# A change to a kernel

A Trainium2 kernel in Tile for eight cores. Each change is traced through the code before it is run; then its result is given, and at the end why.

## The inputs

From the reference program:

~~~python
kernel_name = 'mk_flamingo_gated_d1_seqx_r8_79acd5'
~~~

The reference program's inputs, by name, type and shape, before any split over the cores:

~~~text
x: bfloat16 [2, 512, 128]
ctx_1024: bfloat16 [2, 154, 128]
g_xattn: bfloat16 [1]
g_ffn: bfloat16 [1]
L0_xattn_Wq: bfloat16 [128, 128]
L0_xattn_Wk: bfloat16 [128, 128]
L0_xattn_Wv: bfloat16 [128, 128]
L0_xattn_Wo: bfloat16 [128, 128]
L0_ffn_Wr: bfloat16 [128, 8]
L0_ffn_W1: bfloat16 [8, 128, 512]
L0_ffn_b1: bfloat16 [8, 512]
L0_ffn_W2: bfloat16 [8, 512, 128]
L0_ffn_b2: bfloat16 [8, 128]
~~~

## The kernel

This version passes the check below.

~~~python
import numpy as np
import ml_dtypes
import concourse.bass as bass
import concourse.tile as tile
from concourse import mybir
BF = mybir.dt.bfloat16
HF = mybir.dt.float16
F32 = mybir.dt.float32
U32 = mybir.dt.uint32
U16 = mybir.dt.uint16
ACTF = mybir.ActivationFunctionType
ALU = mybir.AluOpType
AX = mybir.AxisListType
NEG = -1.0e30
BIG = 1.0e38
GROUPS = [list(range(8))]
def input_shard_spec():
    return {
        "x": ("core_a", ("core_b", "hbm"), None),
        "ctx_1024": ("core_a", None, None),
    }
def _key_order():
    return np.array([2 * p + s for s in range(2) for p in range(77)])
def _token_order():
    return np.array([8 * p + 4 * h + t for h in range(2) for p in range(16) for t in range(4)])
def _static_table():
    t = np.zeros((128, 525), np.float32)
    eye = np.eye(128, dtype=np.float32)
    t[:, 0:128] = -eye
    t[:, 128:256] = eye
    t[:, 256:384] = eye - 1.0 / 128.0
    tok = _token_order()
    t[:, 384:512] = tok[:, None] <= tok[None, :]
    for j in range(4):
        t[26 * j:26 * j + 26, 512 + j] = 1.0
    t[:, 516:524] = np.arange(8, dtype=np.float32)[None, :]
    root = np.sqrt(128.0 * 1e-5)
    t[:, 524] = root
    for row in (0, 1):
        col = t[:, 524].astype(ml_dtypes.bfloat16).astype(np.float64)
        t[:, 524] = col
        t[row, 524] += 128.0 * (root - col.mean())
    return t.astype(ml_dtypes.bfloat16)
def _core_table():
    order = _key_order()
    out = np.zeros((8, 128, 538), np.float32)
    for core in range(8):
        q = 128 * (core % 4) + np.arange(128)
        ok = order[None, :] <= q[:, None]
        m = np.where(ok, 0.0, NEG)
        out[core, :, 0:154] = m
        out[core, :, 154:282] = m[:, :128].T
        out[core, :, 282:410] = np.where(ok, BIG, 0.0)[:, :128].T
        out[core, 0:8, 410:538] = (np.arange(8) < core)[:, None]
    return out.astype(ml_dtypes.bfloat16)
def kernel(tc, ins, outs):
    nc = tc.nc
    out = outs[0]
    ET = mybir.EngineType
    stat_d = nc.inline_tensor(_static_table(), name="stat_tab")
    core_d = nc.inline_tensor(_core_table(), name="core_tab")
    with tc.sbuf_pool(name="sb", bufs=1) as sb, tc.psum_pool(name="ps", bufs=1) as ps:
        cnts = sb.tile([128, 16], BF, name="cnts")
        every = [sb.tile([128, 4, 128], BF, name="every%d" % h) for h in range(2)]
        with tc.manual_schedule(engines={ET.PE, ET.DVE, ET.Activation, ET.SP, ET.Pool}):
            _body(tc, ins, out, sb, ps, stat_d, core_d, cnts, every)
def _body(tc, ins, out, sb, ps, stat_d, core_d, cnts, every):
    nc = tc.nc
    pe, dve, act, pool = nc.tensor, nc.vector, nc.scalar, nc.gpsimd
    x_in = ins["x"]
    ctx_in = ins["ctx_1024"]
    Wq, Wk, Wv, Wo = (ins["L0_xattn_" + n] for n in ("Wq", "Wk", "Wv", "Wo"))
    Wr, W1, b1, W2, b2 = (ins["L0_ffn_" + n] for n in ("Wr", "W1", "b1", "W2", "b2"))
    def sbt(shape, dt, name):
        return sb.tile(shape, dt, name=name)
    home = dict(ctxT_p=0, wkT_p=1, xcT_p=2, wqT_p=3, xT_p=7, rb1_p=5, kT_p=0, qr_p=1, s_p0=2, s_p1=3, s_p2=4,
                wvT_p=1, mix=1, t_p0=6, t_p1=5, t_p2=7, t_p3=6, t_p4=5, t_p5=0, t_p6=2, wo2_p=3,
                oA_p=7, oB_p=4, oT_p=6, xr_p=5, cnt_p=0, x1c_p=0, warm=7)
    for e, b in ((0, 2), (2, 3), (3, 7), (4, 4), (5, 6), (6, 1), (1, 5), (7, 0)):
        home["h_p%d" % e] = b
    def pst(shape, name, dt=F32, bank=None):
        bank = home[name] if bank is None else bank
        return ps.tile(shape, dt, name=name, tag="bank%d" % bank)
    def by_half(t):
        return t[:].rearrange("c (h p t) -> c p h t", h=2, p=16)
    def in_order(t):
        return t[:].rearrange("c (p h t) -> c p h t", h=2, p=16)
    x_sb = sbt([128, 128], BF, "x_sb")
    ctx_sb = sbt([77, 2, 128], BF, "ctx_sb")
    wq_sb = sbt([128, 128], BF, "wq_sb")
    wk_sb = sbt([128, 128], BF, "wk_sb")
    wv_sb = sbt([128, 128], BF, "wv_sb")
    wo_sb = sbt([128, 128], BF, "wo_sb")
    wr_sb = sbt([128, 8], BF, "wr_sb")
    w1_sb = sbt([128, 8, 512], BF, "w1_sb")
    w2_sb = sbt([128, 8, 4, 128], BF, "w2_sb")
    b1_sb = sbt([128, 8, 4], BF, "b1_sb")
    b2_sb = sbt([128, 128], BF, "b2_sb")
    g_sb = sbt([128, 2], BF, "g_sb")
    stat = sbt([128, 525], BF, "stat")
    core = sbt([128, 538], BF, "core")
    negI = stat[:, 0:128]
    eyecen = stat[:, 128:384]
    cen = stat[:, 256:384]
    triu = stat[:, 384:512]
    jmask = stat[0:104, 512:516]
    iota8 = stat[:, 516:524]
    epscol = stat[:, 524:525]
    maskq = core[:, 0:154]
    maskqr = core[:, 128:154]
    maskm = core[:, 154:282]
    maskmin = core[:, 282:410]
    gate = core[:, 410:538]
    act.preload_act_table(ACTF.Exp)
    pool.dma_start(out=ctx_sb[:], in_=ctx_in[0].rearrange("(p s) c -> p s c", s=2))
    nc.sync.dma_start(out=x_sb[:], in_=x_in[0])
    nc.sync.dma_start(out=wk_sb[:], in_=Wk[:, :])
    pid = act.partition_id()
    act.dma_start(out=core[:], in_=core_d[bass.ds(pid, 1), :, :].rearrange("a p f -> (a p) f"))
    nc.sync.dma_start(out=wq_sb[:], in_=Wq[:, :])
    nc.sync.dma_start(out=wv_sb[:], in_=Wv[:, :])
    nc.sync.dma_start(out=stat[:], in_=stat_d[:, :])
    nc.sync.dma_start(out=wo_sb[:], in_=Wo[:, :])
    nc.sync.dma_start(out=wr_sb[:], in_=Wr[:, :])
    nc.sync.dma_start(out=g_sb[:, 0:1], in_=ins["g_xattn"][0:1].unsqueeze(0).to_broadcast([128, 1]))
    nc.sync.dma_start(out=g_sb[:, 1:2], in_=ins["g_ffn"][0:1].unsqueeze(0).to_broadcast([128, 1]))
    nc.sync.dma_start(out=w1_sb[:], in_=W1.rearrange("e d f -> d e f"))
    nc.sync.dma_start(out=b1_sb[:], in_=b1.rearrange("e (p c) -> p e c", c=4))
    zero = sbt([128, 512], BF, "zero")
    dve.memset(zero[:].bitcast(F32), 0.0)
    st1 = sbt([128, 9], F32, "st1")
    dve.memset(st1[:, 6:8], 0.0)
    dve.memset(st1[:, 8:9], 128.0 * 1e-5)
    ident = sbt([128, 128], BF, "ident")
    pool.affine_select(out=ident[:], in_=zero[:, 0:128], compare_op=ALU.not_equal, fill=1.0, base=0,
                       pattern=[[-1, 128]], channel_multiplier=1)
    mhalf = sbt([128, 1], F32, "mhalf")
    pool.memset(mhalf[:], -0.5)
    hm0 = sbt([128, 16], F32, "hm0")
    pool.memset(hm0[:], 1.0)
    hm1 = sbt([128, 16], F32, "hm1")
    pool.affine_select(out=hm1[:], in_=hm0[:], compare_op=ALU.is_ge, fill=0.0, base=0,
                       pattern=[[-8, 16]], channel_multiplier=1)
    hm = sbt([128, 16], F32, "hm")
    pool.affine_select(out=hm[:], in_=hm1[:], compare_op=ALU.is_ge, fill=0.0, base=7,
                       pattern=[[8, 16]], channel_multiplier=-1)
    hd = sbt([128, 8], F32, "hd")
    pool.tensor_tensor(out=hd[:, 0:2], in0=hm[:, 8:10], in1=hm[:, 0:2], op=ALU.subtract)
    pool.tensor_copy(hd[:, 2:3], hm[:, 10:11])
    pool.tensor_tensor(out=hd[:, 3:8], in0=hm[:, 11:16], in1=hm[:, 2:7], op=ALU.subtract)
    krem = sbt([128, 4, 128], HF, "krem")
    pool.memset(krem[:, :, 104:128], 0.0)
    mxr = sbt([128, 4, 128], BF, "mxr")
    pool.memset(mxr[:, :, 104:128], 0.0)
    ones = sbt([128, 128], BF, "ones")
    dve.memset(ones[:], 1.0)
    inv = sbt([128, 128], BF, "inv")
    dve.memset(inv[:], 1.0 / 128.0)
    vaug = sbt([128, 16, 9], HF, "vaug")
    dve.memset(vaug[:, :, 8:9], 1.0)
    vrem = sbt([104, 16, 9], HF, "vrem")
    dve.memset(cnts[:], 0.0)
    qhi = sbt([128, 128], HF, "qhi")
    dve.memset(qhi[0:64, :], 0.0)
    wtb = sbt([128, 128], BF, "wtb")
    dve.memset(wtb[:], 0.0)
    dve.memset(b2_sb[:], 0.0)
    nc.sync.dma_start(out=b2_sb[0:16, :], in_=b2[:, :].unsqueeze(0).to_broadcast([2, 8, 128]))
    nc.sync.dma_start(out=w2_sb[:], in_=W2.rearrange("e (p c) d -> p e c d", c=4))
    warm = pst([128, 512], "warm")
    def fill(n, cols=512):
        for _ in range(n):
            pe.matmul(warm[:, 0:cols], zero[:, 0:128], zero[:, 0:cols], start=True, stop=True)
    s2 = pst([128, 3, 154], "s_p2")
    pe.matmul(s2[:], zero[:, 0:128], zero[:, 0:462].rearrange("p (h k) -> p h k", h=3), start=True, stop=False,
              skip_group_check=True)
    fill(3)
    fill(1, 256)
    fill(1, 64)
    dve.bn_stats(st1[:, 0:6], x_sb[:])
    mv1 = sbt([128, 2], F32, "mv1")
    dve.bn_aggr(mv1[:], st1[:])
    rstd1 = sbt([128, 1], HF, "rstd1")
    pool.tensor_tensor(out=rstd1[:], in0=mv1[:, 1:2], in1=mhalf[:], op=ALU.pow)
    xcen = sbt([128, 128], BF, "xcen")
    dve.tensor_scalar(out=xcen[:], in0=x_sb[:], scalar1=mv1[:, 0:1], scalar2=None, op0=ALU.subtract)
    wkT_p = pst([128, 128], "wkT_p", BF)
    pe.transpose(wkT_p[:], wk_sb[:], ident[:])
    wkT = sbt([128, 128], BF, "wkT")
    act.copy(wkT[:], wkT_p[:])
    ctxT_p = pst([128, 2, 78], "ctxT_p", BF)
    for s in range(2):
        pe.transpose(ctxT_p[:, s, 0:77], ctx_sb[:, s, :], ident[0:77, 0:77])
    ctxT = sbt([128, 154], BF, "ctxT")
    act.copy(ctxT[:].rearrange("p (s k) -> p s k", s=2), ctxT_p[:, :, 0:77])
    fill(1, 64)
    wqT_p = pst([128, 128], "wqT_p", BF)
    pe.transpose(wqT_p[:], wq_sb[:], ident[:])
    wqT = sbt([128, 128], BF, "wqT")
    act.copy(wqT[:], wqT_p[:])
    xcT_p = pst([128, 128], "xcT_p", BF)
    pe.transpose(xcT_p[:], xcen[:], ident[:])
    xcT = sbt([128, 128], BF, "xcT")
    dve.tensor_copy(xcT[:], xcT_p[:])
    rb1_p = pst([128, 128], "rb1_p")
    pe.matmul(rb1_p[:], rstd1[:].to_broadcast([128, 128]), ident[:], start=True, stop=True)
    rb1s = sbt([128, 128], F32, "rb1s")
    dve.tensor_copy(rb1s[:], rb1_p[:])
    kT_p = pst([128, 154], "kT_p")
    pe.matmul(kT_p[:], wkT[:], ctxT[:], start=True, stop=True)
    kT = sbt([128, 154], HF, "kT")
    act.copy(kT[:], kT_p[:])
    xT_p = pst([128, 128], "xT_p", BF)
    pe.transpose(xT_p[:], x_sb[:], ident[:])
    xT = sbt([128, 128], BF, "xT")
    dve.tensor_copy(by_half(xT), in_order(xT_p))
    hp = sbt([128, 8, 2], HF, "hp")
    pool.tensor_copy(hp[:], hm[:, 0:8].unsqueeze(2).to_broadcast([128, 8, 2]))
    ctxr = sbt([128, 4, 26], BF, "ctxr")
    pool.tensor_copy(ctxr[:], ctxT[:, 128:154].unsqueeze(1).to_broadcast([128, 4, 26]))
    jm = sbt([104, 16], F32, "jm")
    pool.affine_select(out=jm[:].rearrange("p (r j) -> p r j", r=4), in_=hm0[0:104, :].rearrange("p (r j) -> p r j", r=4),
                       compare_op=ALU.is_ge, fill=0.0, base=0, pattern=[[0, 4], [-26, 4]], channel_multiplier=1)
    pool.affine_select(out=vrem[:, :, 8:9].rearrange("p (r j) d -> p r (j d)", r=4),
                       in_=jm[:].rearrange("p (r j) -> p r j", r=4),
                       compare_op=ALU.is_ge, fill=0.0, base=25, pattern=[[0, 4], [26, 4]], channel_multiplier=-1)
    qr_p = pst([128, 128], "qr_p")
    pe.matmul(qr_p[:], wqT[:], xcT[:], start=True, stop=True)
    qT = sbt([128, 128], HF, "qT")
    seen = sbt([1, 10], F32, "seen")
    dve.tensor_tensor(out=qT[:], in0=qr_p[:], in1=rb1s[:], op=ALU.mult)
    kblk = sbt([128, 16, 154], HF, "kblk")
    def hcol(h):
        return hm[:, h:h + 1] if h < 8 else hd[:, h - 8:h - 7]
    def kheads(h, n):
        dve.tensor_tensor(
            out=kblk[:, h:h + n, :].rearrange("p h (a b) -> p h a b", b=2),
            in0=kT[:].rearrange("p (a b) -> p a b", b=2).unsqueeze(1).to_broadcast([128, n, 77, 2]),
            in1=hp[:, h:h + n, :].unsqueeze(2).to_broadcast([128, n, 77, 2]), op=ALU.mult)
    def kheada(h):
        act.activation(kblk[:, h, :], kT_p[:], ACTF.Copy, scale=hcol(h))
    kheads(1, 1)
    kheads(2, 3)
    kheads(5, 3)
    kheada(0)
    act.copy(s2[:], maskq.unsqueeze(1).to_broadcast([128, 3, 154]))
    kheada(8)
    kheada(9)
    kheada(10)
    def kheadp(h):
        pool.tensor_tensor(out=kblk[:, h, :], in0=kT[:], in1=hcol(h).to_broadcast([128, 154]), op=ALU.mult)
    for h in (12, 13, 14):
        kheadp(h)
    def kremc(r, n):
        pool.tensor_copy(krem[:, r:r + n, 0:104].rearrange("p r (j k) -> p r j k", j=4),
                         kblk[:, 4 * r:4 * r + 4 * n, 128:154].rearrange("p (r j) k -> p r j k", r=n))
    HEADS = ((0, 1), (2, 3, 4), (5, 6, 7), (8, 9, 10), (11, 12, 13), (14, 15), ())
    REST = ((2, 3), (3, 3), (6, 0), (6, 1))
    mx = sbt([128, 16], BF, "mx")
    scale = float(1.0 / np.sqrt(8.0))
    pm = sbt([128, 7, 4, 128], HF, "pm")
    s_ps, t_ps = {}, {}
    def smask(g, lo=0, n=3):
        if lo == 0:
            s_ps[g] = s_ps[g + 3] = pst([128, 3, 154], "s_p%d" % g)
        pe.matmul(s_ps[g][:, lo:lo + n, :], ident[:], maskq.unsqueeze(1).to_broadcast([128, n, 154]), start=(lo == 0),
                  stop=False, skip_group_check=True)
    def score(g, parts):
        h0, n = HEADS[g][0], len(HEADS[g])
        s_p = s_ps[g]
        lo = 0
        for m in parts:
            pe.matmul(s_p[:, lo:lo + m, :], qT[:], kblk[:, h0 + lo:h0 + lo + m, :], start=False, stop=(lo + m == n),
                      skip_group_check=True)
            lo += m
    def rowmax(g):
        h0, n = HEADS[g][0], len(HEADS[g])
        dve.tensor_reduce(out=mx[:, h0:h0 + n], in_=s_ps[g][:, 0:n, :], op=ALU.max, axis=AX.X)
    def mexp(eng, r, n=1):
        eng.tensor_tensor(
            out=mxr[:, r:r + n, 0:104].rearrange("p r (j k) -> p r j k", j=4),
            in0=mx[:, 4 * r:4 * r + 4 * n].rearrange("p (r j) -> p r j", r=n).unsqueeze(3).to_broadcast([128, n, 4, 26]),
            in1=maskqr.unsqueeze(1).unsqueeze(1).to_broadcast([128, n, 4, 26]), op=ALU.subtract)
    def tmask(g):
        t_ps[g] = pst([128, 4, 128], "t_p%d" % g)
        n = len(HEADS[g])
        pe.matmul(t_ps[g][:, 0:n, :], ident[:], maskm.unsqueeze(1).to_broadcast([128, n, 128]), start=True,
                  stop=False, skip_group_check=True)
    def tpre(g):
        masked = g in t_ps
        t_p = t_ps[g] if masked else pst([128, 4, 128], "t_p%d" % g)
        t_ps[g] = t_p
        q = qT if g < 3 else qhi
        for j, h in enumerate(HEADS[g]):
            pe.matmul(t_p[:, j, :], kblk[:, h, 0:128], q[:], start=(j == 0 and not masked), stop=False,
                      skip_group_check=True)
        for r, (b, j) in enumerate(REST):
            if b == g:
                pe.matmul(t_p[:, j, :], krem[:, r, :], qT[:] if r < 2 else qhi[:], start=(j == 0), stop=False,
                          skip_group_check=True)
    def tfin(g):
        t_p = t_ps[g]
        used = [mx[:, h:h + 1].to_broadcast([128, 128]) for h in HEADS[g]]
        used += [mxr[:, r, :] for r, (b, j) in enumerate(REST) if b == g]
        n = len(used)
        for j, m in enumerate(used):
            pe.matmul(t_p[:, j, :], m, negI, start=False, stop=(j == n - 1), skip_group_check=True)
        act.activation(pm[:, g, 0:n, :], t_p[:, 0:n, :], ACTF.Exp, scale=scale)
    def tmin(eng, g):
        n = len(HEADS[g])
        v = pm[:, g, 0:n, :].bitcast(U16)
        eng.tensor_tensor(out=v, in0=v, in1=maskmin.bitcast(U16).unsqueeze(1).to_broadcast([128, n, 128]), op=ALU.min)
    smask(0)
    smask(1, 0, 2)
    score(0, (1, 1))
    rowmax(0)
    smask(1, 2, 1)
    score(1, (1, 1, 1))
    rowmax(1)
    s_ps[2] = s_ps[5] = s2
    score(2, (3,))
    rowmax(2)
    kremc(0, 2)
    kheadp(11)
    mexp(pool, 0)
    kheadp(15)
    wvT_p = pst([128, 128], "wvT_p", BF)
    pe.transpose(wvT_p[:], wv_sb[:], ident[:])
    wvT = sbt([128, 128], BF, "wvT")
    act.copy(wvT[:], wvT_p[:])
    act.copy(qhi[64:128, :], qT[64:128, :])
    tmask(0)
    tpre(0)
    tfin(0)
    mix = pst([128, 280], "mix")
    v_p, vr_p, wrm_p = mix[:, 0:128], mix[0:104, 128:256], mix[:, 256:280]
    tpre(1)
    score(3, (3,))
    rowmax(3)
    tfin(1)
    wr_p = pst([128, 8], "wr_p", bank=0)
    pe.matmul(wr_p[:], cen, wr_sb[:], start=True, stop=True)
    wrf = sbt([128, 8], F32, "wrf")
    wrh = sbt([128, 16], BF, "wrh")
    act.copy(wrf[:], wr_p[:])
    act.copy(wrh[:, 0:8], wr_p[:])
    tpre(2)
    score(4, (3,))
    rowmax(4)
    mexp(pool, 1)
    kremc(2, 2)
    tg = sbt([128, 2], F32, "tg")
    act.activation(tg[:], g_sb[:], ACTF.Tanh)
    tfin(2)
    score(5, (2,))
    rowmax(5)
    tmin(pool, 1)
    tpre(3)
    tfin(3)
    pe.matmul(v_p, ctxT[:, 0:128], wvT[:], start=True, stop=True, skip_group_check=True)
    pe.matmul(vr_p, ctxr[:].rearrange("p j k -> p (j k)"), wvT[:], start=True, stop=True, skip_group_check=True)
    tpre(4)
    tfin(4)
    tmask(5)
    tpre(5)
    dve.tensor_copy(vaug[:, :, 0:8], v_p.rearrange("p (h d) -> p h d", h=16))
    mexp(dve, 2, 2)
    dve.tensor_tensor(out=vrem[:, :, 0:8].rearrange("p (r j) d -> p r j d", r=4),
                      in0=vr_p.rearrange("p (r j d) -> p r j d", r=4, j=4),
                      in1=jmask.unsqueeze(1).unsqueeze(3).to_broadcast([104, 4, 4, 8]), op=ALU.mult)
    tfin(5)
    tpre(6)
    tfin(6)
    wo2_p = pst([128, 256], "wo2_p")
    wo2 = sbt([128, 256], BF, "wo2")
    mf = sbt([128, 8], F32, "mf")
    tmin(pool, 2)
    pool.tensor_tensor(out=wrh[:, 8:16], in0=wrf[:], in1=wrh[:, 0:8], op=ALU.subtract)
    tmin(dve, 3)
    with tc.collective(replica_groups=GROUPS, shared_outs=[cnts[0:8, :], every[0][:], every[1][:]], sems=3) as cc:
        rc, rf = cc.sems[0], cc.sems[1:]
        slot = {h: (g, j) for g, hs in enumerate(HEADS) for j, h in enumerate(hs)}
        oA_p = pst([128, 8, 9], "oA_p")
        oB_p = pst([128, 8, 9], "oB_p")
        oT_p = pst([128, 128], "oT_p", HF)
        rs = sbt([128, 16], F32, "rs")
        o_n = sbt([128, 128], HF, "o_n")
        def weighted(o_p, base, lo, hi, order):
            for i, h in enumerate(order):
                g, j = slot[h]
                pe.matmul(o_p[:, h - base, :], pm[:, g, j, :], vaug[:, h, :], start=(i == 0), stop=False,
                          skip_group_check=True)
            for r in range(lo // 4, hi // 4):
                pe.matmul(o_p[:, 4 * r - base:4 * r - base + 4, :], pm[0:104, REST[r][0], REST[r][1], :], vrem[:, 4 * r:4 * r + 4, :],
                          start=False, stop=(r == hi // 4 - 1), skip_group_check=True)
        def recip(o_p, lo, hi):
            dve.reciprocal(rs[:, lo:hi].unsqueeze(2), o_p[:, :, 8:9])
        def norm(o_p, lo, hi):
            dve.tensor_tensor(
                out=o_n[:, 8 * lo:8 * hi].rearrange("p (h d) -> p h d", d=8), in0=o_p[:, :, 0:8],
                in1=rs[:, lo:hi].unsqueeze(2).to_broadcast([128, hi - lo, 8]), op=ALU.mult)
        xr_p = pst([128, 384], "xr_p")
        x1_p = xr_p[:, 256:384]
        xl_p = xr_p[:, 0:128]
        rb2_p = xr_p[:, 128:256]
        lg_p = wrm_p[:, 16:24]
        h_tiles, y_tiles = {}, {}
        def hstart(e):
            h_p = h_tiles[e] = pst([128, 4, 128], "h_p%d" % e)
            pe.matmul(h_p[:], ident[:], b1_sb[:, e, :].unsqueeze(2).to_broadcast([128, 4, 128]), start=True, stop=False)
        def ytile(es, bank):
            y_p = pst([128, len(es), 128], "y_p%d" % es[0], bank=bank)
            for i, e in enumerate(es):
                y_tiles[e] = y_p[:, i, :]
        weighted(oA_p, 0, 0, 8, range(8))
        tmin(dve, 4)
        recip(oA_p, 0, 8)
        pe.matmul(wo2_p[:], wo_sb[:], eyecen, start=True, stop=True)
        pe.matmul(wrm_p[:, 8:16], wo_sb[:], wrh[:, 0:8], start=True, stop=False, skip_group_check=True)
        pe.matmul(wrm_p[:, 8:16], wo_sb[:], wrh[:, 8:16], start=False, stop=True, skip_group_check=True)
        dve.tensor_scalar(out=mf[:], in0=wrm_p[:, 8:16], scalar1=tg[:, 0:1], scalar2=None, op0=ALU.mult)
        act.preload_act_table(ACTF.Gelu)
        norm(oA_p, 0, 8)
        weighted(oB_p, 8, 8, 16, (8, 9, 10, 14, 15, 11, 12, 13))
        identh = sbt([128, 128], HF, "identh")
        pool.tensor_copy(identh[:], ident[:])
        mh = sbt([128, 16], BF, "mh")
        pool.tensor_copy(mh[:, 0:8], mf[:])
        pool.tensor_tensor(out=mh[:, 8:16], in0=mf[:], in1=mh[:, 0:8], op=ALU.subtract)
        pe.matmul(xl_p, cen, xT[:], start=True, stop=False, skip_group_check=True)
        recip(oB_p, 8, 16)
        norm(oB_p, 8, 16)
        dve.tensor_scalar(out=wo2[:], in0=wo2_p[:], scalar1=tg[:, 0:1], scalar2=None, op0=ALU.mult)
        x1c_p = pst([128, 129], "x1c_p")
        pe.matmul(x1c_p[:, 0:128], xT[:], cen, start=True, stop=False, skip_group_check=True)
        pe.matmul(x1c_p[:, 128:129], inv[:], epscol, start=False, stop=False, skip_group_check=True)
        hstart(0)
        hstart(3)
        pe.transpose(oT_p[:], o_n[:], identh[:])
        oT = sbt([128, 128], HF, "oT")
        dve.tensor_copy(by_half(oT), in_order(oT_p))
        pe.matmul(lg_p, xT[:], wrh[:, 0:8], start=True, stop=False, skip_group_check=True)
        pe.matmul(lg_p, xT[:], wrh[:, 8:16], start=False, stop=False, skip_group_check=True)
        pe.matmul(x1_p, xT[:], ident[:], start=False, stop=False, skip_group_check=True)
        hstart(4)
        pe.matmul(x1c_p[:, 0:128], oT[:], wo2[:, 128:256], start=False, stop=True, skip_group_check=True)
        pe.matmul(lg_p, oT[:], mh[:, 0:8], start=False, stop=False, skip_group_check=True)
        pe.matmul(lg_p, oT[:], mh[:, 8:16], start=False, stop=True, skip_group_check=True)
        pe.matmul(xl_p, wo2[:, 128:256], oT[:], start=False, stop=False, skip_group_check=True)
        pe.matmul(x1_p, oT[:], wo2[:, 0:128], start=False, stop=True, skip_group_check=True)
        sq = sbt([128, 129], F32, "sq")
        var2 = sbt([128, 1], F32, "var2")
        act.activation(sq[:], x1c_p[:], ACTF.Square, scale=float(1.0 / np.sqrt(128.0)), accum_out=var2[:])
        rstd2 = sbt([128, 1], BF, "rstd2")
        pool.tensor_tensor(out=rstd2[:], in0=var2[:], in1=mhalf[:], op=ALU.pow)
        top = sbt([128, 8], F32, "top")
        dve.max(top[:], lg_p)
        idx = sbt([128, 8], U32, "idx")
        dve.max_index(idx[:], top[:], lg_p)
        oh = sbt([128, 2, 8], BF, "oh")
        dve.tensor_tensor(
            out=oh[:], in0=iota8.unsqueeze(1).to_broadcast([128, 2, 8]),
            in1=idx[:, 0:2].unsqueeze(2).to_broadcast([128, 2, 8]), op=ALU.is_equal)
        ohf = oh[:].rearrange("p k e -> p (k e)")
        xl = sbt([128, 128], F32, "xl")
        act.copy(xl[:], xl_p)
        x1 = sbt([128, 128], F32, "x1")
        act.copy(x1[:], x1_p)
        hstart(2)
        hstart(5)
        cnt_p = pst([128, 16], "cnt_p")
        pe.matmul(cnt_p[:], ones[:], ohf, start=True, stop=True)
        hstart(6)
        cnt = sbt([1, 16], BF, "cnt")
        act.copy(cnt[:], cnt_p[0:1, :])
        gap = sbt([128, 1], F32, "gap")
        dve.tensor_tensor(out=gap[:], in0=top[:, 0:1], in1=top[:, 1:2], op=ALU.subtract)
        pe.matmul(rb2_p, rstd2[:].to_broadcast([128, 128]), ident[:], start=True, stop=True, skip_group_check=True)
        hstart(7)
        gap2 = sbt([128, 1], F32, "gap2")
        dve.scalar_tensor_tensor(out=gap2[:], in0=gap[:], scalar=0.5, in1=rstd2[:], op0=ALU.mult, op1=ALU.mult)
        th = sbt([128, 1], F32, "th")
        act.activation(th[:], gap2[:], ACTF.Tanh)
        x2T = sbt([128, 128], BF, "x2T")
        dve.tensor_tensor(out=x2T[:], in0=rb2_p, in1=xl[:], op=ALU.mult)
        hT = sbt([128, 8, 4, 128], BF, "hT")
        def hmain(e, cs=range(4)):
            if e == 1:
                h_tiles[e] = pst([128, 4, 128], "h_p%d" % e)
            h_p = h_tiles[e]
            for c in cs:
                pe.matmul(h_p[:, c, :], w1_sb[:, e, c:512:4], x2T[:], start=(e == 1), stop=(e == 1 or c == 3))
        def gelu(e):
            act.activation(hT[:, e], h_tiles[e][:] if e != 1 else hb[:], ACTF.Gelu)
        def ymain(e):
            for c in range(4):
                pe.matmul(y_tiles[e], hT[:, e, c, :], w2_sb[:, e, c, :], start=(c == 0), stop=(c == 3),
                          skip_group_check=True)
        hmain(0)
        gelu(0)
        hmain(1)
        tv = sbt([128, 2], F32, "tv")
        dve.tensor_scalar(out=tv[:, 0:1], in0=th[:], scalar1=0.5, scalar2=0.5, op0=ALU.mult, op1=ALU.add)
        dve.tensor_scalar(out=tv[:, 1:2], in0=th[:], scalar1=-0.5, scalar2=0.5, op0=ALU.mult, op1=ALU.add)
        ohw = sbt([128, 2, 8], F32, "ohw")
        dve.scalar_tensor_tensor(
            out=ohw[:], in0=oh[:], scalar=tg[:, 1:2],
            in1=tv[:].unsqueeze(2).to_broadcast([128, 2, 8]), op0=ALU.mult, op1=ALU.mult)
        hb = sbt([128, 4, 128], F32, "hb")
        dve.tensor_tensor(out=hb[:], in0=h_tiles[1][:], in1=b1_sb[:, 1, :].unsqueeze(2).to_broadcast([128, 4, 128]),
                          op=ALU.add)
        inc = cc.remote_dma_broadcast_einops(cnts[0:8, :], cnt[:], remote_sem=rc, repeat="R p f -> S (R p) f")
        cc.wait_inc(rc, inc, acquire=[cnts[0:8, :]])
        hmain(2)
        gelu(2)
        gelu(1)
        hmain(3)
        gelu(3)
        wk2 = sbt([128, 2, 8], F32, "wk2")
        rk_p = pst([128, 16], "rk_p", bank=2)
        pe.matmul(rk_p[:], triu, ohf, start=True, stop=False, skip_group_check=True)
        pe.matmul(rk_p[:], gate, cnts[:], start=False, stop=True, skip_group_check=True)
        for t in (wtb[:, 0:16], wk2[:]):
            dve.scalar_tensor_tensor(
                out=t if len(t.shape) == 3 else t.rearrange("p (k e) -> p k e", k=2),
                in0=rk_p[:].rearrange("p (k e) -> p k e", k=2), scalar=160.0, in1=ohw[:], op0=ALU.is_le, op1=ALU.mult)
        wt = sbt([128, 8], F32, "wt")
        dve.tensor_tensor(out=wt[:], in0=wk2[:, 0, :], in1=wk2[:, 1, :], op=ALU.add)
        hmain(4)
        gelu(4)
        ytile((0, 1), 5)
        def ypart(e, cs):
            for c in cs:
                pe.matmul(y_tiles[e], hT[:, e, c, :], w2_sb[:, e, c, :], start=(c == 0), stop=(c == 3),
                          skip_group_check=True)
        def comb(e, acc):
            dve.tensor_copy(seen[:, e:e + 1], y_tiles[e][0:1, 0:1])
            nxt = sbt([128, 128], F32 if e < 7 else BF, "acc%d" % e)
            dve.scalar_tensor_tensor(out=nxt[:], in0=y_tiles[e], scalar=wt[:, e:e + 1], in1=acc, op0=ALU.mult,
                                     op1=ALU.add)
            return nxt[:]
        ypart(0, (0, 1))
        wtT_p = pst([128, 128], "wtT_p", BF, bank=2)
        pe.transpose(wtT_p[:], wtb[:], ident[:])
        wtT = sbt([128, 128], BF, "wtT")
        dve.tensor_copy(wtT[:], wtT_p[:])
        ypart(0, (2, 3))
        sc = comb(0, x1[:])
        ytile((2,), 3)
        ymain(2)
        sc = comb(2, sc)
        wb_p = pst([128, 128], "wb_p", bank=2)
        hmain(5, (0, 1))
        pe.matmul(wb_p[:], wtT[:], b2_sb[:], start=True, stop=True, skip_group_check=True)
        hmain(5, (2, 3))
        gelu(5)
        dve.tensor_copy(seen[:, 8:9], wb_p[0:1, 0:1])
        base = sbt([128, 128], F32, "base")
        dve.tensor_tensor(out=base[:], in0=wb_p[:], in1=sc, op=ALU.add)
        ymain(1)
        sc = comb(1, base[:])
        hmain(6)
        gelu(6)
        ytile((3,), 7)
        ymain(3)
        sc = comb(3, sc)
        ytile((4,), 4)
        ymain(4)
        sc = comb(4, sc)
        hmain(7)
        gelu(7)
        for e, b in ((5, 3), (6, 5), (7, 2)):
            ytile((e,), b)
            ymain(e)
            sc = comb(e, sc)
        res = [sc[64 * h:64 * h + 64, :] for h in range(2)]
        incs = [cc.remote_dma_broadcast_einops(every[h][:], res[h], remote_sem=rf[h],
                                                repeat="R (p t) f -> S (R p) t f", sizes={"t": 4}) for h in range(2)]
        for h in range(2):
            cc.wait_inc(rf[h], incs[h], acquire=[every[h][:]])
    halves = out[:, :, :].flatten().rearrange("(p h f) -> p h f", p=128, h=2)
    for h in range(2):
        nc.sync.dma_start(out=halves[:, h, :], in_=every[h][:].rearrange("p t f -> p (t f)"))
~~~

## The check

Each version is built for the chip and then run in the instruction-level simulator with its race detector on. The run must end, and the outputs must be finite and agree with the reference within bounds. A version can fail by a data race, a semaphore race, a deadlock, NaN or inf, wrong values, a read of memory that it has not written, or a refusal by the build. The simulator fills memory that was never written with NaN and refuses most reads of bytes that still belong to an earlier tile. Tile gives a tile its slot at its first write; tiles of one tag take their slots in the order in which the code first writes them, while other ready work may be reordered; a deadlock over slots is found when the kernel is built. The race detector takes semaphore waits and drains, with what follows from them, as order. Queue order serves between TensorE's matmuls and transposes, except in the row-tile case below; on another engine it does not order a compute instruction's write after an earlier compute instruction's read, whatever the distance. It also counts as data races, when nothing orders them, two engines on one PSUM bank and 32-partition quadrant, reads included; two matmuls from different row tiles of one tiling mode into one bank and quadrant; and two Pool instructions in which different Q7 cores both read or both write the same 16 partitions, the cores being counted from each operand's start partition. A wait on an engine's compute instruction covers its earlier compute instructions. Most reads of SBUF or PSUM bytes last written under another tensor's name are refused, padding included.

## Change 1, to the kernel above

~~~diff
--- before.py
+++ after.py
@@ -73,7 +73,7 @@
     Wr, W1, b1, W2, b2 = (ins["L0_ffn_" + n] for n in ("Wr", "W1", "b1", "W2", "b2"))
     def sbt(shape, dt, name):
         return sb.tile(shape, dt, name=name)
-    home = dict(ctxT_p=0, wkT_p=1, xcT_p=2, wqT_p=3, xT_p=7, rb1_p=5, kT_p=0, qr_p=1, s_p0=2, s_p1=3, s_p2=4,
+    home = dict(ctxT_p=0, wkT_p=1, xcT_p=2, wqT_p=3, xT_p=6, rb1_p=5, kT_p=0, qr_p=1, s_p0=2, s_p1=3, s_p2=4,
                 wvT_p=1, mix=1, t_p0=6, t_p1=5, t_p2=7, t_p3=6, t_p4=5, t_p5=0, t_p6=2, wo2_p=3,
                 oA_p=7, oB_p=4, oT_p=6, xr_p=5, cnt_p=0, x1c_p=0, warm=7)
     for e, b in ((0, 2), (2, 3), (3, 7), (4, 4), (5, 6), (6, 1), (1, 5), (7, 0)):
@@ -176,7 +176,8 @@
               skip_group_check=True)
     fill(3)
     fill(1, 256)
-    fill(1, 64)
+    xT_p = pst([128, 128], "xT_p", BF)
+    pe.transpose(xT_p[:], x_sb[:], ident[:])
     dve.bn_stats(st1[:, 0:6], x_sb[:])
     mv1 = sbt([128, 2], F32, "mv1")
     dve.bn_aggr(mv1[:], st1[:])
@@ -184,6 +185,8 @@
     pool.tensor_tensor(out=rstd1[:], in0=mv1[:, 1:2], in1=mhalf[:], op=ALU.pow)
     xcen = sbt([128, 128], BF, "xcen")
     dve.tensor_scalar(out=xcen[:], in0=x_sb[:], scalar1=mv1[:, 0:1], scalar2=None, op0=ALU.subtract)
+    xT = sbt([128, 128], BF, "xT")
+    dve.tensor_copy(by_half(xT), in_order(xT_p))
     wkT_p = pst([128, 128], "wkT_p", BF)
     pe.transpose(wkT_p[:], wk_sb[:], ident[:])
     wkT = sbt([128, 128], BF, "wkT")
@@ -210,10 +213,6 @@
     pe.matmul(kT_p[:], wkT[:], ctxT[:], start=True, stop=True)
     kT = sbt([128, 154], HF, "kT")
     act.copy(kT[:], kT_p[:])
-    xT_p = pst([128, 128], "xT_p", BF)
-    pe.transpose(xT_p[:], x_sb[:], ident[:])
-    xT = sbt([128, 128], BF, "xT")
-    dve.tensor_copy(by_half(xT), in_order(xT_p))
     hp = sbt([128, 8, 2], HF, "hp")
     pool.tensor_copy(hp[:], hm[:, 0:8].unsqueeze(2).to_broadcast([128, 8, 2]))
     ctxr = sbt([128, 4, 26], BF, "ctxr")
@@ -228,6 +227,7 @@
     pe.matmul(qr_p[:], wqT[:], xcT[:], start=True, stop=True)
     qT = sbt([128, 128], HF, "qT")
     seen = sbt([1, 10], F32, "seen")
+    dve.tensor_copy(seen[:, 9:10], qr_p[0:1, 0:1])
     dve.tensor_tensor(out=qT[:], in0=qr_p[:], in1=rb1s[:], op=ALU.mult)
     kblk = sbt([128, 16, 154], HF, "kblk")
     def hcol(h):
@@ -482,7 +482,9 @@
         th = sbt([128, 1], F32, "th")
         act.activation(th[:], gap2[:], ACTF.Tanh)
         x2T = sbt([128, 128], BF, "x2T")
-        dve.tensor_tensor(out=x2T[:], in0=rb2_p, in1=xl[:], op=ALU.mult)
+        halves = (slice(0, 64), slice(64, 128))
+        for t in halves:
+            dve.tensor_tensor(out=x2T[:, t], in0=rb2_p[:, t], in1=xl[:, t], op=ALU.mult)
         hT = sbt([128, 8, 4, 128], BF, "hT")
         def hmain(e, cs=range(4)):
             if e == 1:
@@ -496,7 +498,9 @@
             for c in range(4):
                 pe.matmul(y_tiles[e], hT[:, e, c, :], w2_sb[:, e, c, :], start=(c == 0), stop=(c == 3),
                           skip_group_check=True)
-        hmain(0)
+        for t in halves:
+            for c in range(4):
+                pe.matmul(h_tiles[0][:, c, t], w1_sb[:, 0, c:512:4], x2T[:, t], start=False, stop=(t is halves[1] and c == 3))
         gelu(0)
         hmain(1)
         tv = sbt([128, 2], F32, "tv")
@@ -557,10 +561,10 @@
         dve.tensor_copy(seen[:, 8:9], wb_p[0:1, 0:1])
         base = sbt([128, 128], F32, "base")
         dve.tensor_tensor(out=base[:], in0=wb_p[:], in1=sc, op=ALU.add)
+        hmain(6)
+        gelu(6)
         ymain(1)
         sc = comb(1, base[:])
-        hmain(6)
-        gelu(6)
         ytile((3,), 7)
         ymain(3)
         sc = comb(3, sc)
@@ -578,6 +582,6 @@
                                                 repeat="R (p t) f -> S (R p) t f", sizes={"t": 4}) for h in range(2)]
         for h in range(2):
             cc.wait_inc(rf[h], incs[h], acquire=[every[h][:]])
-    halves = out[:, :, :].flatten().rearrange("(p h f) -> p h f", p=128, h=2)
+    rows = out[:, :, :].flatten().rearrange("(p h f) -> p h f", p=128, h=2)
     for h in range(2):
-        nc.sync.dma_start(out=halves[:, h, :], in_=every[h][:].rearrange("p t f -> p (t f)"))
+        nc.sync.dma_start(out=rows[:, h, :], in_=every[h][:].rearrange("p t f -> p (t f)"))
~~~

### Trace

1. The diff, hunk by hunk.
 a. `home` moves `xT_p` from bank 7 to bank 6.
 b. The first `fill(1, 64)` into `warm` (bank 7) goes; `xT_p` is allocated there and `pe.transpose(xT_p[:], x_sb[:], ident[:])` is issued instead.
 c. The `xT` tile and its DVE copy move up, behind `xcen`.
 d. The old `xT_p`/`xT` block behind `kT` is removed.
 e. A DVE copy `seen[:, 9:10] <- qr_p[0:1, 0:1]` is added (bank 1).
 f. `x2T` is produced in two column halves, with a new name `halves` (bank 5 read, SBUF written).
 g. `hmain(0)` becomes eight matmuls of 64 columns into `h_p0` (bank 2).
 h. `hmain(6)` and `gelu(6)` (bank 1) move ahead of `ymain(1)`/`comb(1)` (bank 5).
 i. The output view is renamed from `halves` to `rows`.

2. Bank 6 order. The tiles of tag `bank6`, in order of first write, are now `xT_p`, `t_p0`, `t_p3`, `oT_p`, `h_p5`. `xT_p` is the first tenant, so its transpose waits for no slot. `t_p0` is first written by `tmask(0)`, whose slot needs the only reader of `xT_p` to finish: `dve.tensor_copy(by_half(xT), in_order(xT_p))`. On DVE that copy stands far ahead of anything depending on `t_p0`. No slot cycle.

3. Bank 7 order. It was `warm`, `xT_p`, `t_p2`, `oA_p`, `h_p3`, `y_p3`; now `t_p2` follows `warm`. The last `warm` write is the `fill(1, 64)` after the `ctxT_p` transposes, and `tpre(2)` comes much later on the same engine. `warm` has no reader. Both use the full 128 rows, so no row-tile conflict arises between TensorE writes. `t_p2` opens with `start=(j == 0)` because `masked` is false for g=2; that clears the bank's bits, so `warm` data cannot be added in. The Exp reads slices 0..2, each written by `tpre(2)`.

4. Does the early transpose meet unwritten inputs or a cycle? `x_sb` comes from a sync DMA issued before. `ident` is written by `pool.affine_select(out=ident[:], in_=zero[:, 0:128], ...)`, whose input is DVE's first memset. Pool has only the `ctx_sb` DMA issue ahead of it. None of these waits on PE. PE now stalls for `ident` and `x_sb` a little earlier than at `wkT_p`, which needed `ident` anyway. The operands are bf16 in and bf16 out, the same dtype on both sides, as TensorE transposes require, 256 bytes per partition. Closed.

5. The DVE copy after `xcen`. DVE order: `bn_stats`, `bn_aggr`, `xcen`, `xT` copy, `xcT` copy. The `xT` copy waits only on the PE transpose that precedes `wkT_p`. PE's `xcT_p` transpose waits on `xcen`, already ahead of the copy. `ident`'s production does not depend on this copy. No cycle. The permutation views are unchanged: `in_order` reads column 8p+4h+t, `by_half` writes it at that same natural index of `xT_p`'s layout into the h-p-t storage. All 128 columns of `xT` are written once, well before the `xl_p` and `x1c_p` matmuls read them. The removed block held no other writes.

6. The `seen` copy. `seen = sbt([1, 10], ...)` is the line directly before it, so the name exists. Column 9 is in bounds; `comb` uses 0..7 and `wb_p` uses 8, so nothing overlaps. The input is one PSUM operand at partition 0, fp32, legal on VectorE; the output is fp32 SBUF. `qr_p` is fully written by its matmul. The next bank 1 tenant, `wvT_p`, must wait for both DVE readers of `qr_p`; the later one is the `qT` multiply. `rb1s` feeds that multiply with fewer DVE instructions between than before. Does that expose a stale read? The Trainium skill's Vector page warns that the drain does not make a same-engine read-after-write safe, so the distance is not what protects it; Tile's tracking of RAW between `rb1s` and `qT` puts the wait in whatever the spacing.

7. `x2T` in halves. `slice(0, 64)` and `slice(64, 128)` cover 128 columns exactly. `rb2_p[:, t]` is xr_p columns 128..191 then 192..255; `xl[:, t]` matches. One operand is PSUM and one SBUF. All bytes of both were written: `rb2_p` by the broadcast matmul, `xl` by `act.copy(xl[:], xl_p)`. Could another engine touch bank 5 during the second half? ACT's `xl` and `x1` copies read bank 5, but the `rb2_p` matmul in the same tensor had to be ordered behind them, and DVE is ordered behind that matmul. PE's next write to bank 5 is `h_p1`, a new tile of tag `bank5`, whose first write in `hmain(1)` waits for the release of `xr_p`, that is for both DVE halves.

8. The matmuls of expert 0. Trip t=0..63, c=0: output columns 0..63, moving `x2T[:, 0:64]`, 64 columns each. c=3: columns 384..447. Second half, c=0: 64..127; last, c=3: 448..511. Together all 512 columns get one addition each, onto the bias written by `hstart(0)` with `start=True` over the whole tile. All are `start=False`, so has_written stays set and every one accumulates. No other `start` hits bank 2 while `h_p0` holds it: `rk_p`, `wtT_p`, `wb_p` and `y_p7` come later in that tag.
 The first half reads `x2T` columns 0..63 while DVE may write 64..127: disjoint bytes. The second half waits for the second DVE write.

9. The group flag. `stop=(t is halves[1] and c == 3)`: the loop hands out the tuple's own objects, so it is true exactly at the eighth matmul. The old form also closed the bank-wide group from `hstart(0)` with one matmul covering only a quarter of it (`c == 3`), so a closing matmul with a smaller extent is the same kind of closure. `gelu(0)` then reads the whole tile and waits for the last write; PE moves to bank 5. The 64-column contiguous output is within one bank.

10. Name clashes. `halves` as a tuple is used only by the two loops; the output stage now builds `rows` and indexes `rows[:, h, :]`, the same [128, 512] rows as before. `t` is reused later by `for t in (wtb[:, 0:16], wk2[:])`, which rebinds it; no closure captures it. Closed.

11. `hmain(6)` earlier. Its inputs are `h_p6` (bias already placed in bank 1 by `hstart(6)`), `w1_sb` and `x2T`; none depends on `comb(1)`. `gelu(6)` on ACT follows `gelu(5)` and writes `hT[:, 6]`, disjoint from `hT[:, 1]` that `ymain(1)` reads. `ymain(1)` still writes `y_tiles[1]`, in the same bank 5 tile as `y_tiles[0]`. Its `start` clears bits only, and `comb(0)`'s DVE reads of that bank are tracked as same-bank accesses of one tensor. `comb(1)` still follows `base`. The bank 7 and bank 4 tiles `y_p3` and `y_p4` need `gelu(3)` and `gelu(4)`, both earlier on ACT. `h_p7` was started before. No wait points backwards.

12. Weighing. The collective, its semaphores and its acquire regions are untouched. The riskiest new access is the first-half matmuls on `x2T[:, 0:64]` into `h_p0` while DVE still works in bank 5 on the second half; it closes because the columns are disjoint, the PSUM banks are 2 and 5, and `h_p1` cannot take bank 5 before `xr_p` is released. The arithmetic per element is unchanged. What is left is only the unseen group check with the narrower closing matmul. Forecast: the version passes.

Verdict before the run: it passes the check (chance of passing: 88 in 100).

### Result

The version passed the check.

## Why change 1 passed

A near version deadlocked:

~~~text
concourse.bass_interp.DeadlockException: Deadlock detected!
Tile xT_p_182 (needed by I-183, InstMatmult from kernel.py::180) is waiting for a slot of tag 'bank7' of pool 'ps' (bufs=1); all of that tag's slots are held by warm_175.
If the tiles on a line above must be live at the same time, raise bufs= for their tag or give some of them another tag.
Core 0, ins I-192, InstTensorCopy from kernel.py::189 deadlocked waiting for instruction I-183, InstMatmult from kernel.py::180 to complete in instruction I-192
Core 0, ins I-194, InstMatmult from kernel.py::191 deadlocked waiting for instruction I-183, InstMatmult from kernel.py::180 to start in instruction I-194
[cut]
~~~

From that version to this one:

~~~diff
--- before.py
+++ after.py
@@ -74,5 +74,5 @@
     def sbt(shape, dt, name):
         return sb.tile(shape, dt, name=name)
-    home = dict(ctxT_p=0, wkT_p=1, xcT_p=2, wqT_p=3, xT_p=7, rb1_p=5, kT_p=0, qr_p=1, s_p0=2, s_p1=3, s_p2=4,
+    home = dict(ctxT_p=0, wkT_p=1, xcT_p=2, wqT_p=3, xT_p=6, rb1_p=5, kT_p=0, qr_p=1, s_p0=2, s_p1=3, s_p2=4,
                 wvT_p=1, mix=1, t_p0=6, t_p1=5, t_p2=7, t_p3=6, t_p4=5, t_p5=0, t_p6=2, wo2_p=3,
                 oA_p=7, oB_p=4, oT_p=6, xr_p=5, cnt_p=0, x1c_p=0, warm=7)
@@ -228,4 +228,5 @@
     qT = sbt([128, 128], HF, "qT")
     seen = sbt([1, 10], F32, "seen")
+    dve.tensor_copy(seen[:, 9:10], qr_p[0:1, 0:1])
     dve.tensor_tensor(out=qT[:], in0=qr_p[:], in1=rb1s[:], op=ALU.mult)
     kblk = sbt([128, 16, 154], HF, "kblk")
~~~

The easiest place to break was the slot of `xT_p`. The change issues `pe.transpose(xT_p[:], x_sb[:], ident[:])` between two uses of `warm`: one `fill(1, 64)` is removed there, but another still stands after the `ctxT_p` transposes. PE is listed in `tc.manual_schedule`, so its instructions keep their written order.

`xT_p=6` keeps this right. `xT_p` is then the first tile written in tag `bank6`, so no earlier tenant has to leave. `t_p0`, next in that tag, needs only the `xT` copy, which DVE issues long before.

The near version differs in this entry: `xT_p=7` shares `bank7` with `warm`. It also lacks the `seen` copy of `qr_p`, a DVE read of bank 1 that has no part in this wait. Its message says `xT_p_182` waits for a slot held by `warm_175`. `warm` cannot be released before its last `fill`, and that `fill` stands behind the waiting transpose, I-183, on PE: a cycle with `bufs=1`. I-192, likely the `xT` copy, waits for I-183 to complete; I-194, likely the `wkT_p` transpose, waits for it to start.

The starting kernel also has `xT_p=7`, but there the transpose comes after the last `fill`, so `warm` was already finished.

The deciding rule, a slot given at first write, is in the statement of the check; the message names the held tag.

On a chip. No chip run of this version is shown, and a pass in the simulator leaves that open.

The trace in hindsight. The forecast was right, and step 2 decided it: `xT_p` is the first tenant of bank 6. Step 3 noted that `warm` is written again later, but drew no cycle from it for bank 7.

Three statements are false. Step 3, "The Exp reads slices 0..2": `REST` has the entry `(2, 3)`, so `tpre(2)` also writes slice 3 and `tfin(2)` reads slices 0..3. Step 5, "writes it at that same natural index": the value is read at column 8p+4h+t and written at 64h+4p+t. Step 6, "with fewer DVE instructions between than before": one stood between `rb1s` and the `qT` multiply before (the `xT` copy), and one stands there now (the `seen` copy).

The pass settles the doubt left in step 12, the group check with the narrower closing matmul; that step rested on unprinted code.

To carry over. When a PSUM tile's first write is moved earlier on an engine with a fixed order, check that the previous tile of its tag has no use left behind that write; a tag with one slot otherwise deadlocks at the build.
